# A change to a kernel

A Trainium2 kernel in raw Bass. Each change is traced through the code before it is run; then its result is given, and at the end why.

## The inputs

From the reference program:

~~~python
kernel_name = 'mk_gnn_ffn_d4_gnn_r32_3b1894'
~~~

The reference program's inputs, by name, type and shape:

~~~text
x: float32 [256, 768]
src: int32 [8192]
dst: int32 [8192]
edge_type_34: int32 [8192]
L0_gnn_W1: float32 [768, 6144]
L0_gnn_a_src1: float32 [8, 768]
L0_gnn_a_dst1: float32 [8, 768]
L0_gnn_b1: float32 [6144]
L0_gnn_W2: float32 [6144, 768]
L0_gnn_a_src2: float32 [1, 768]
L0_gnn_a_dst2: float32 [1, 768]
L0_gnn_b2: float32 [768]
L0_ffn_fc1_w: float32 [96, 768]
L0_ffn_fc1_b: float32 [96]
L0_ffn_fc2_w: float32 [768, 96]
L0_ffn_fc2_b: float32 [768]
L0_ffn_gate_pair: float32 [6, 2, 768]
L0_ffn_atom_in_w: float32 [5, 96, 768]
L0_ffn_atom_in_b: float32 [5, 96]
L0_ffn_atom_out_w: float32 [5, 768, 96]
L0_ffn_atom_out_b: float32 [5, 768]
L0_ffn_balance_bias: float32 [6, 2]
L1_gnn_W1: float32 [768, 6144]
L1_gnn_a_src1: float32 [8, 768]
L1_gnn_a_dst1: float32 [8, 768]
L1_gnn_b1: float32 [6144]
L1_gnn_W2: float32 [6144, 768]
L1_gnn_a_src2: float32 [1, 768]
L1_gnn_a_dst2: float32 [1, 768]
L1_gnn_b2: float32 [768]
L1_ffn_W1: float32 [512, 768]
L1_ffn_b1: float32 [512]
L1_ffn_W2: float32 [768, 512]
L1_ffn_b2: float32 [768]
L1_ffn_Wo: float32 [768, 768]
L1_ffn_bo: float32 [768]
L1_ffn_gamma: float32 [768]
L1_ffn_beta: float32 [768]
L2_gnn_W: float32 [768, 768]
L2_gnn_b: float32 [768]
L2_ffn_router_w: float32 [768, 8]
L2_ffn_router_b: float32 [8]
L2_ffn_w1: float32 [8, 768, 64]
L2_ffn_w2: float32 [8, 768, 64]
L2_ffn_w3: float32 [8, 64, 768]
L3_gnn_W_rel: float32 [34, 768, 768]
L3_gnn_W_root: float32 [768, 768]
L3_gnn_b_rgcn: float32 [768]
L3_gnn_W_gcn: float32 [768, 768]
L3_gnn_b_gcn: float32 [768]
L3_ffn_Wr: float32 [768, 8]
L3_ffn_br: float32 [8]
L3_ffn_W1: float32 [8, 768, 96]
L3_ffn_b1: float32 [8, 96]
L3_ffn_W2: float32 [8, 96, 768]
L3_ffn_b2: float32 [8, 768]
L3_ffn_ln_g: float32 [768]
L3_ffn_ln_b: float32 [768]
~~~

## The kernel

This version passes the check below. Parts that the changes do not touch are left out, as marked.

~~~python
from contextlib import ExitStack, contextmanager
import numpy as np
import concourse.bass as bass
from concourse import mybir
FP32 = mybir.dt.float32
BF16 = mybir.dt.bfloat16
FP32R = mybir.dt.float32r
INT32 = mybir.dt.int32
UINT32 = mybir.dt.uint32
ALU = mybir.AluOpType
ACT = mybir.ActivationFunctionType
AX = mybir.AxisListType
P = 128
N = 256
M = N // P
D = 768
K = D // P
E = 8192
ET = E // P
G = 4
RING = 3
HEADS = 8
REL = 34
HALF = D // 2
NONE = -1.0e30
LN_EPS = 1e-5
DUMP = REL * N
ROWS = DUMP + 2 * N
NCLS, ATOMS, FH = 6, 5, 96
INNER = 512
EXP2, HID2 = 8, 64
EXP3, HID3 = 8, 96
class Steps:
    def __init__(self, eng, sem):
        self.eng, self.sem, self.base, self.n = eng, sem, 0, 0
    def __call__(self, ins):
        ins.then_inc(self.sem, 1)
        self.n += 1
        self.eng.wait_ge(self.sem, self.base + self.n)
    @contextmanager
    def loop(self, first, last, each):
        before = self.n
        with self.eng.Fori(first, last) as i:
            self.base, self.n = (i - first) * each + before, 0
            yield i
            assert self.n == each, self.n
        self.base, self.n = 0, before + (last - first) * each
def gnn_ffn_kernel(nc, t):
    ctx = ExitStack()
    with ctx:
        def sb(name, shape, dt=FP32):
            return ctx.enter_context(nc.sbuf_tensor(name, shape, dt))
        def sem(name):
            return ctx.enter_context(nc.semaphore(name))
# ... lines 55 to 58 left out
        xT_hi = sb("xT_hi", [P, K, N], FP32R)
        xT_lo = sb("xT_lo", [P, K, N], FP32R)
        h_hi = sb("h_hi", [P, M, D], FP32R)
        h_lo = sb("h_lo", [P, M, D], FP32R)
        hid_hi = sb("hid_hi", [P, K, N], FP32R)
        hid_lo = sb("hid_lo", [P, K, N], FP32R)
# ... lines 65 to 93 left out
        first = sb("first", [P, G])
# ... lines 95 to 130 left out
        def batches(buf):
            return buf[:, 0:RING * G * N // 2].bitcast(BF16).rearrange("p (a g n) -> p a g n", a=RING, g=G)
        all_src, all_dst = batches(spare), batches(a_bc[:, :, :].rearrange("p a n -> p (a n)"))
        hrow = prob[0:FH + 1, 0, :]
        bank = [ctx.enter_context(nc.psum_tensor(f"bank{i}", [P, 512], FP32)) for i in range(8)]
        table = nc.dram_tensor("table", (ROWS, N), FP32, kind="Internal").ap()
# ... lines 137 to 140 left out
        w_used = sem("w_used")
# ... lines 142 to 154 left out
        ln_var, ln_std, ln_xn, ln_t, ln_high, ln_low = [sem("ln_" + s) for s in ("var", "std", "xn", "t", "high", "low")]
# ... lines 156 to 161 left out
        f_mm = [sem(f"ffn{s}_mm") for s in range(4)]
        f_act = [sem(f"ffn{s}_act") for s in range(4)]
        f_dve = [sem(f"ffn{s}_dve") for s in range(4)]
        g_mm, g_kept, g_high, g_low, g_out = [sem("gcn_" + s) for s in ("mm", "kept", "high", "low", "out")]
# ... lines 166 to 170 left out
        def nth(c):
            return c - 1 if c < C_GAT[1] else c - 3
        NTH_GAT = (0, 18)
        SHAPES = {C_FFN0: (P, (3, 3), (ATOMS + 1) * FH), C_FFN0 + 1: (FH + 1, (3, 3), D), C_FFN1: (P, (3, 3), INNER),
                  C_FFN1 + 1: (P, (3, 1), D), C_FFN2: (P, (3, 3), INNER), C_FFN2 + 1: (P, (3, 3), INNER),
                  C_FFN2 + 2: (P, (3, 1), D), C_FFN3 + 1: (HID3 + 1, (3, 3), D), C_FFN3 + 2: (HID3 + 1, (1, 1), D)}
        WHOLE = (P, (3, 3), D)
        def used(c):
            return c + 3
        NCONST = 7
        LD_MID = {1: 16 * 3, 2: 16 * 6, 3: 16 * 11}
        def row_tiles(dram, n):
            return dram.rearrange("(k p) n -> p k n", p=n)
        def flat(ap):
            return ap.rearrange("p a b -> p (a b)")
        NODE_BANKS = [[(3, 0, 512, 0), (5, 0, 256, 512)], [(6, 0, 512, 0), (7, 0, 256, 512)]]
        SUM_BANKS = [[(0, 0, 512, 0), (2, 0, 256, 512)], [(1, 0, 512, 0), (2, 256, 512, 512)]]
        HT3 = [[flat(ap[0:HID3 + 1, 2 * j:2 * j + 2, :]) for ap in (hid_hi, hid_lo)] for j in range(3)] + \
              [[ap[0:HID3 + 1, 0, 0:512] for ap in (h_hi, h_lo)]]
        ZT = [flat(ap[0:FH + 1, 2:6, :])[:, 0:ATOMS * P] for ap in (hid_hi, hid_lo)]
        REL_A = [alpha, prob]
        REL_T = [(hid_hi, hid_lo), (xT_hi, xT_lo)]
        block = ctx.enter_context(nc.Block())
        @block.sync
        def _(sp):
            sp.dma_start(x_sb[:, :, :], row_tiles(t["x"], P)).then_inc(ld_x, 16)
            for j, name in enumerate(("src", "dst", "edge_type_34")):
                sp.dma_start(edge_i[:, j, :], t[name]).then_inc(ld_edge, 16)
            def load(n, dram, shape=WHOLE):
                rows_, tiles, cols = shape
                even = rows_ - rows_ % 16
                for p in range(2):
                    part = row_tiles(dram, rows_)[:, p * tiles[0]:p * tiles[0] + tiles[p], :]
                    sp.wait_ge(w_high[p], n)
                    sp.wait_ge(w_low[p], n)
                    sp.dma_start(w_in[0:even, p, 0:tiles[p], 0:cols], part[0:even]).then_inc(w_full[p], 16)
                    if even < rows_:
                        sp.dma_start(w_in[even:rows_, p, 0:tiles[p], 0:cols], part[even:rows_]).then_inc(w_row[p], 16)
            def load_chunk(c, dram):
                load(nth(c), dram, SHAPES.get(c, WHOLE))
            def gat(layer):
                w1, w2, n0 = t[f"L{layer}_gnn_W1"], t[f"L{layer}_gnn_W2"], NTH_GAT[layer]
                load(n0 + 1, w1[:, 0:D])
                if layer == 0:
                    sp.wait_ge(zeroed, 1)
                    sp.dma_start(table.rearrange("(p t) n -> p t n", p=P),
                                 zrow[:, :].unsqueeze(1).to_broadcast([P, ROWS // P, N])).then_inc(cleared, 16)
                with sp.Fori(0, HEADS - 1) as h:
                    load(h * 2 + (n0 + 2), w1[:, bass.ds((h + 1) * D, D)])
                    load(h * 2 + (n0 + 3), w2[bass.ds(h * D, D), :])
                load(n0 + 2 * HEADS, w2[(HEADS - 1) * D:HEADS * D, :])
# ... lines 222 to 244 left out
        def _(pool):
# ... lines 246 to 249 left out
            pool.memset(hat[:, :], 1.0).then_inc(w_used, 2)
            pool.memset(first[:, :], 0.0).then_inc(b_taken, 1)
            for p in range(2):
                pool.memset(small[:, p:p + 1], 0.0).then_inc(w_high[p], 1)
# ... lines 254 to 266 left out
            def index(b):
                pool.wait_ge(e_added, b * (16 * G) + 16)
                pool.wait_ge(b_first, b + 1)
                step(pool.tensor_tensor(row_f[:, :], spill[:, bass.ds(b * G, G)], first[:, :], ALU.mult))
                step(pool.tensor_tensor(row_f[:, :], row_f[:, :], key[:, bass.ds(b * G, G)], ALU.add))
                pool.sem_inc(b_turn, 1)
                step(pool.tensor_copy(row_i[:, :], row_f[:, :]))
                pool.sem_inc(b_taken, 1)
            def add(b, g):
                pool.wait_ge(b_kept, b * 2 + (g // 2 + 1))
                pool.wait_ge(e_added, b * (16 * G) + (16 * g + 16))
                pool.sem_inc(b_turn, 1)
                pool.indirect_dma_start(
                    out=table, out_offset=bass.IndirectOffsetOnAxis(ap=row_i[:, g:g + 1], axis=0),
                    in_=rows[:, g, :], in_offset=None, compute_op=ALU.add).then_inc(e_added, 16)
            def batch(b):
                index(b)
                for g in range(G):
                    add(b, g)
            def gat(layer):
                c0, n0, b0 = C_GAT[layer], NTH_GAT[layer], layer * HEADS
                def head(h):
                    batch(h + (b0 - 1))
                with step.loop(1, HEADS - 1, 3) as h:
                    head(h)
                batch(HEADS - 2 + b0)
                batch(HEADS - 1 + b0)
# ... lines 294 to 296 left out
            pool.indirect_dma_start(
                out=table, out_offset=bass.IndirectOffsetOnAxis(ap=dump_i[:, :], axis=0),
                in_=zrow[:, :], in_offset=None, compute_op=ALU.add).then_inc(e_added, 16)
            for layer in range(2):
                gat(layer)
        @block.tensor
        def _(pe):
            def mm(out, lhsT, rhs, start=True, stop=True, **kw):
                return pe.matmul(out, lhsT, rhs, start=start, stop=stop, **kw)
            def mm3(outs, lhsT, start, stop, **kw):
                for a in range(2):
                    for out, rhs in outs:
                        for b in range(2 - a):
                            last = mm(out, lhsT[a], rhs[b], start and a + b == 0, stop and a == 1, **kw)
                return last
            def part(hi, lo, *idx):
                return hi[idx], lo[idx]
            def weights(n):
                for p in range(2):
                    pe.wait_ge(w_low[p], n + 1)
            def chunk(c):
                weights(nth(c))
            def seed(banks):
                for b in banks:
                    last = mm(bank[b][:, :], zero[:, 0:P], zero[:, :], True, False, skip_group_check=True)
                return last
            def transposed(i):
                for m in range(M):
                    pe.wait_ge(ln_xn, 2 * i + m + 1)
                    for j in range(3):
                        for k in (2 * j, 2 * j + 1):
                            last = pe.transpose(bank[3 + j][:, (k % 2) * N + m * P:(k % 2) * N + (m + 1) * P],
                                                xn[:, m, k * P:(k + 1) * P], ident[:, :])
                        if m == M - 1:
                            last.then_inc(ln_t, 1)
                pe.wait_ge(ln_low, 3 * i + 3)
            def nodes(m, banks, lhs, rhs):
                n = len(lhs)
                for k in range(n):
                    last = mm3([(bank[b][:, c0:c1], rhs(k, o, o + c1 - c0)) for (b, c0, c1, o) in banks[m]],
                               lhs[k], k == 0, k == n - 1)
                return last
            def add(m, lhs, rhs, end=False):
                n = len(lhs)
                for k in range(n):
                    last = mm3([(bank[b][:, c0:c1], rhs(k, o, o + c1 - c0)) for (b, c0, c1, o) in SUM_BANKS[m]],
                               lhs[k], False, end and k == n - 1, skip_group_check=True)
                return last
            def node_tile(hi, lo, m, ks):
                return [(hi[:, k, m * P:(m + 1) * P], lo[:, k, m * P:(m + 1) * P]) for k in range(ks)]
            def of_w(half, rows_=P):
                return lambda k, c0, c1: (w_hi[0:rows_, half, k, c0:c1], w_lo[0:rows_, half, k, c0:c1])
            def of_h(sm, c0, c1):
                return h_hi[:, sm, c0:c1], h_lo[:, sm, c0:c1]
            def batch_keys(b):
                pe.wait_ge(b_hot, b + 1)
                for g in range(G):
                    last = mm(bank[7][:, g * P:(g + 1) * P], ones[:, :], kdiag[:, g, :])
                last.then_inc(b_key, 1)
            def batch_rows(b, j, to=7):
                pe.wait_ge(b_same, b + 1)
                if j == 1 and to == 7:
                    pe.wait_ge(b_kept, b * 2 + 1)
                for g in range(2):
                    last = mm(bank[to][:, g * N:(g + 1) * N], same[:, 2 * j + g, :], osrc[:, 2 * j + g, :])
                last.then_inc(b_rows, 1)
            def spread(u):
                pe.wait_ge(scored, u + 1)
                for m in range(M):
                    last = mm(bank[7][:, m * P:(m + 1) * P], scal[:, m:m + 1].to_broadcast([P, P]), ident[:, :])
                last.then_inc(src_row, 1)
            def turn(u):
                pe.wait_ge(normed, u + 1)
                for sm in range(M):
                    for m in range(M):
                        last = pe.transpose(bank[7][:, sm * N + m * P:sm * N + (m + 1) * P], alpha[:, m, sm * P:(sm + 1) * P], ident[:, :])
                last.then_inc(aT_mm, 1)
            def parts_kept(u):
                pe.wait_ge(aT_low, u + 1)
                pe.wait_ge(h_low, u * 2 + 2)
            def gat(layer, between=lambda: None):
                c0, n0, b0 = C_GAT[layer], NTH_GAT[layer], layer * HEADS
                def up(h, n, first=False):
                    for m, banks in ((0, (5, 6)), (1, (3, 4))):
                        if not first:
                            pe.wait_ge(z_kept, (h + HEADS * layer) * 3 + (-2 if m == 0 else 0))
                        if m == 1:
                            between() if first else batch_rows(h + (b0 - 1), 0)
                        for k in range(K):
                            if m == 0 and k % 3 == 0:
                                pe.wait_ge(w_low[k // 3], n + 1)
                            last = mm3([(bank[banks[j]][:, 0:HALF], part(w_hi, w_lo, slice(0, P), 0, k, slice(j * HALF, (j + 1) * HALF)))
                                        for j in range(2)],
                                       part(xT_hi, xT_lo, slice(0, P), k, slice(m * P, (m + 1) * P)), k == 0, k == K - 1)
                        last.then_inc(*((h_mm, 1) if m == 0 else (w_used, 2 if first else 1)))
                    if not first:
                        batch_rows(h + (b0 - 1), 1)
                def down(h, n, i0, i1, last_head=False):
                    for i in range(i0, i1):
                        m, k = i // K, i % K
                        if m == 0 and k % 2 == 0:
                            pe.wait_ge(hid_low, (h + HEADS * layer) * 3 + (k // 2 + 1))
                        if m == 0 and k % 3 == 0:
                            pe.wait_ge(w_low[k // 3], n + 1)
                        last = mm3([(bank[b][:, c0_:c1], of_w(1)(k, o, o + c1 - c0_)) for (b, c0_, c1, o) in SUM_BANKS[m]],
                                   part(hid_hi, hid_lo, slice(0, P), k, slice(m * P, (m + 1) * P)), False,
                                   last_head and k == K - 1, skip_group_check=True)
                    if i1 == M * K:
                        last.then_inc(w_used, 2 if last_head else 1)
                def attend(h):
                    for j, b in enumerate((5, 3, 4)):
                        for k in (2 * j, 2 * j + 1):
                            for sm in range(M):
                                last = mm3([(bank[b][:, (k % 2) * N:(k % 2 + 1) * N], part(aT_hi, aT_lo, slice(0, P), sm))],
                                           of_h(sm, k * P, (k + 1) * P), sm == 0, sm == M - 1)
                        last.then_inc(att_mm, 1)
# ... lines 413 to 444 left out
            transposed(0)
            def count():
                def count_batch(b, a):
                    pe.wait_ge(e_hot, b + 1)
                    for g in range(G):
                        for m in range(M):
                            last = mm(bank[0][:, m * N:(m + 1) * N], all_dst[:, a, g, m * P:(m + 1) * P], all_src[:, a, g, :],
                                      False, False, skip_group_check=True)
                    last.then_inc(e_used, 1)
                with pe.Fori(0, ET // G // RING) as i:
                    for a in range(RING):
                        count_batch(i * RING + a, a)
                for a in range(ET // G % RING):
                    count_batch(ET // G // RING * RING + a, a)
                mm(bank[0][:, :], zero[:, 0:P], zero[:, :], False, True, skip_group_check=True).then_inc(e_cnt, 1)
            gat(0, count)
            transposed(1)
            chunk(C_FFN0)
            for k in range(K):
                last = mm3([(bank[3][0:FH, 0:N], part(xT_hi, xT_lo, slice(0, P), k))], of_w(0)(k, 0, FH), k == 0, k == K - 1)
            last.then_inc(f_mm[0], 1)
            for a in range(ATOMS):
                for k in range(K):
                    last = mm3([(bank[4][0:FH, a * NCLS:(a + 1) * NCLS], part(xT_hi, xT_lo, slice(0, P), k, slice(0, NCLS)))],
                               of_w(0)(k, (a + 1) * FH, (a + 2) * FH), k == 0, k == K - 1)
            last.then_inc(w_used, 1)
            pe.wait_ge(f_dve[0], 3)
            mm(bank[5][0:FH + 1, 0:2 * NCLS], ones[0:NCLS, 0:FH + 1], flat(wdiag[:, :, :])).then_inc(f_mm[0], 1)
            pe.wait_ge(f_dve[0], 7)
            chunk(C_FFN0 + 1)
            hid0 = [part(hid_hi, hid_lo, slice(0, FH + 1), 0, slice(m * P, (m + 1) * P)) for m in range(M)]
            nodes(0, NODE_BANKS, [hid0[0]] + [(ZT[0][:, d * P:(d + 1) * P], ZT[1][:, d * P:(d + 1) * P]) for d in range(ATOMS)],
                  of_w(1, FH + 1)).then_inc(f_mm[0], 1)
            nodes(1, NODE_BANKS, [hid0[1]], of_w(1, FH + 1)).then_inc(w_used, 1)
            transposed(2)
            gat(1)
            transposed(3)
            def columns(count, half, hi, lo, ks, first_bank, marks):
                for c in range(count):
                    for k in range(ks):
                        last = mm3([(bank[first_bank + c // 2][:, (c % 2) * N:(c % 2 + 1) * N], part(hi, lo, slice(0, P), k))],
                                   of_w(half)(k, c * P, (c + 1) * P), k == 0, k == ks - 1)
                    if c % 2:
                        last.then_inc(marks[c // 2], 1)
            chunk(C_FFN1)
            columns(INNER // P, 0, xT_hi, xT_lo, K, 3, (f_mm[1], w_used))
            pe.wait_ge(b_kept, 4 * HEADS)
            for sm in range(M):
                for m in range(M):
                    last = pe.transpose(bank[1][:, sm * N + m * P:sm * N + (m + 1) * P], cnt[:, 0, m, sm * P:(sm + 1) * P], ident[:, :])
            last.then_inc(e_cntT, 1)
            pe.wait_ge(f_dve[1], 2)
            chunk(C_FFN1 + 1)
            columns(K, 1, hid_hi, hid_lo, INNER // P, 5, (f_mm[1], f_mm[1], w_used))
            pe.wait_ge(f_dve[1], 5)
            chunk(C_FFN1 + 2)
            nodes(0, NODE_BANKS, node_tile(xT_hi, xT_lo, 0, K), of_w(0)).then_inc(f_mm[1], 1)
            nodes(1, NODE_BANKS, node_tile(xT_hi, xT_lo, 1, K), of_w(0)).then_inc(w_used, 1)
            def gcn(s, half, c):
                chunk(c)
                nodes(0, NODE_BANKS, node_tile(xT_hi, xT_lo, 0, K), of_w(half)).then_inc(g_mm, 1)
                nodes(1, NODE_BANKS, node_tile(xT_hi, xT_lo, 1, K), of_w(half)).then_inc(w_used, 1)
                pe.wait_ge(e_cntT_low, 1)
                pe.wait_ge(g_low, 2 * s + 2)
                for m in range(M):
                    nodes(m, NODE_BANKS, [part(cntT_hi, cntT_lo, slice(0, P), sm, slice(m * P, (m + 1) * P)) for sm in range(M)],
                          of_h).then_inc(g_out, 1)
            def router(s):
                pe.wait_ge(rw_low, s - 1)
                for m in range(M):
                    for k in range(K):
                        last = mm3([(bank[6][:, m * 8:(m + 1) * 8], part(rw_hi, rw_lo, slice(0, P), slice(k * 8, (k + 1) * 8)))],
                                   part(xT_hi, xT_lo, slice(0, P), k, slice(m * P, (m + 1) * P)), k == 0, k == K - 1)
                last.then_inc(f_mm[s], 1)
            transposed(4)
            gcn(0, 1, C_GCN2)
            transposed(5)
            router(2)
            for half, banks in ((0, (3, 4)), (1, (5, 7))):
                chunk(C_FFN2 + half)
                for m, b in enumerate(banks):
                    for k in range(K):
                        last = mm3([(bank[b][:, :], of_w(half)(k, 0, INNER))], part(xT_hi, xT_lo, slice(0, P), k, slice(m * P, (m + 1) * P)),
                                   k == 0, k == K - 1)
                last.then_inc(w_used, 1)
            pe.wait_ge(f_dve[2], 2)
            for j in range(2):
                for k in (2 * j, 2 * j + 1):
                    for m in range(M):
                        last = pe.transpose(bank[3 + j][:, (k % 2) * N + m * P:(k % 2) * N + (m + 1) * P],
                                            flat(neg_b[:, 2 * m:2 * m + 2, :])[:, k * P:(k + 1) * P], ident[:, :])
                last.then_inc(f_mm[2], 1)
            pe.wait_ge(f_dve[2], 4)
            chunk(C_FFN2 + 2)
            nodes(0, NODE_BANKS, node_tile(hid_hi, hid_lo, 0, INNER // P), of_w(0)).then_inc(f_mm[2], 1)
            nodes(1, NODE_BANKS, node_tile(hid_hi, hid_lo, 1, INNER // P), of_w(0)).then_inc(w_used, 1)
            transposed(6)
            seed((0, 1, 2))
            chunk(C_ROOT)
            add(0, node_tile(xT_hi, xT_lo, 0, K), of_w(1))
            add(1, node_tile(xT_hi, xT_lo, 1, K), of_w(1)).then_inc(w_used, 1)
            def turn_rel(r, half):
                pe.wait_ge(r_norm, r + 1)
                for sm in range(M):
                    for m in range(M):
                        last = pe.transpose(bank[7][:, sm * N + m * P:sm * N + (m + 1) * P], REL_A[half][:, m, sm * P:(sm + 1) * P], ident[:, :])
                last.then_inc(r_t, 1)
            def mean(r):
                pe.wait_ge(r_tlow, r + 1)
                for j in range(3):
                    for k in (2 * j, 2 * j + 1):
                        for sm in range(M):
                            last = mm3([(bank[3 + j][:, (k % 2) * N:(k % 2 + 1) * N], part(aT_hi, aT_lo, slice(0, P), sm))],
                                       of_h(sm, k * P, (k + 1) * P), sm == 0, sm == M - 1)
                    last.then_inc(r_mm, 1)
            def relation(r, half, ahead=True, end=False):
                if ahead:
                    turn_rel(r + 1, 1 - half)
                pe.wait_ge(r_low, r * 3 + 3)
                weights(r + nth(C_REL))
                add(0, node_tile(*REL_T[half], 0, K), of_w(half), end)
                if ahead:
                    mean(r + 1)
                add(1, node_tile(*REL_T[half], 1, K), of_w(half), end).then_inc(w_used, 1)
            turn_rel(0, 0)
            pe.wait_ge(x_low, 1)
# ... lines 571 to 580 left out
            chunk(C_FFN3)
            nodes(0, NODE_BANKS, node_tile(xT_hi, xT_lo, 0, K), of_w(1)).then_inc(f_mm[3], 1)
            pe.wait_ge(f_dve[3], 1)
            nodes(1, NODE_BANKS, node_tile(xT_hi, xT_lo, 1, K), of_w(1)).then_inc(w_used, 1)
            pe.wait_ge(f_dve[3], 3)
            for j in range(4):
                for e in (2 * j, 2 * j + 1):
                    for m in range(M):
                        last = pe.transpose(bank[3 + j][0:HID3 + 1, (e % 2) * N + m * P:(e % 2) * N + (m + 1) * P],
                                            ge[:, m, e, :], ident[:, :])
                last.then_inc(f_mm[3], 1)
            pe.wait_ge(f_dve[3], 7)
            chunk(C_FFN3 + 1)
# ... lines 594 to 599 left out
        def _(act):
# ... lines 601 to 606 left out
            act.dma_start(sbias[:, 10:16], t["L1_ffn_b2"]).then_inc(ld_const, 16)
            def row_bc(out, dram, mark):
                act.dma_start(out, dram.partition_broadcast(P)).then_inc(mark, 16)
            def load_heads(layer, h):
                for j, a in enumerate(("a_src1", "a_dst1")):
                    row_bc(a_bc[:, j, :], t[f"L{layer}_gnn_{a}"][bass.ds(h, 1), :].rearrange("a n -> (a n)"), ld_a)
            def load_last(layer):
                for j, a in enumerate(("a_src2", "a_dst2")):
                    row_bc(a_bc[:, j, :], t[f"L{layer}_gnn_{a}"][0, :], ld_a)
            def keep(out, ps, mark, func=ACT.Copy, **kw):
                act.activation(out, ps, func, **kw).then_inc(mark, 1)
            odd_rows = [0, 0]
            def high(n, free, half, shape=WHOLE):
                rows_, tiles, cols = shape
                act.wait_ge(w_used, free)
                for p in range(2):
                    act.wait_ge(w_full[p], n * 16)
                    if rows_ % 16:
                        odd_rows[p] += 16
                        act.wait_ge(w_row[p], odd_rows[p])
                    keep(w_hi[0:rows_, half, 3 * p:3 * p + tiles[p], 0:cols], w_in[0:rows_, p, 0:tiles[p], 0:cols], w_high[p])
            def high_chunk(c):
                high(nth(c), used(c - 2), c % 2, SHAPES.get(c, WHOLE))
            deviations = [0]
            def deviation(*tiles):
                for m in tiles:
                    deviations[0] += 1
                    act.wait_ge(ln_var, deviations[0])
                    keep(std[:, m:m + 1], mv[:, m, 1:2], ln_std, ACT.Sqrt, bias=LN_EPS)
            def transposed(i):
                for j in range(3):
                    act.wait_ge(ln_t, 3 * i + j + 1)
                    keep(flat(xT_hi[:, 2 * j:2 * j + 2, :]), bank[3 + j][:, :], ln_high)
            def attend(u, ahead):
                act.wait_ge(masked, u + 1)
                for m in range(M):
                    keep(prob[:, m, :], score[:, m, :], exped, ACT.Exp, bias=small[:, m:m + 1])
                ahead()
                act.wait_ge(aT_mm, u + 1)
                keep(flat(aT_hi[:, :, :]), bank[7][:, :], aT_high)
            def batch_rows(b, j, at=7):
                if j == 0:
                    act.wait_ge(e_added, b * (16 * G) + 16)
                act.wait_ge(b_rows, b * 2 + (j + 1))
                keep(flat(rows[:, 2 * j:2 * j + 2, :]), bank[at][:, :], b_kept)
            def gat(layer, after):
                c0, n0, b0 = C_GAT[layer], NTH_GAT[layer], layer * HEADS
                def head(h, ahead, first_head=False, last_head=False):
                    u = h + 9 * layer
                    for m, banks in ((0, (5, 6)), (1, (3, 4))):
                        if m == 0:
                            act.wait_ge(h_mm, h + (HEADS * layer + 1))
                        else:
                            act.wait_ge(w_used, h * 2 + used(c0))
                        for out, mark in ((h_sb, h_kept), (h_hi, h_high)):
                            for j in range(2):
                                keep(out[:, m, j * HALF:(j + 1) * HALF], bank[banks[j]][:, 0:HALF], mark)
                        if not first_head:
                            batch_rows(h + (b0 - 1), m)
                    if not last_head:
                        high(h * 2 + (n0 + 2), h * 2 + (c0 + 3), 0)
                    attend(u, ahead)
                    n2 = n0 + 2 * HEADS if last_head else h * 2 + (n0 + 3)
                    if last_head:
                        high(n2, h * 2 + (c0 + 4), 1)
                    a = (h + HEADS * layer) * 3
                    for j, b in enumerate((5, 3, 4)):
                        act.wait_ge(att_mm, a + (j + 1))
                        for k in (2 * j, 2 * j + 1):
                            last = act.activation(z_b[:, k, :], bank[b][:, (k % 2) * N:(k % 2 + 1) * N], ACT.Identity,
                                                  bias=b1_head[:, k:k + 1])
                        last.then_inc(z_kept, 1)
                    for j in range(3):
                        act.wait_ge(z_neg, a + (j + 1))
                        keep(neg_b[:, 2 * j:2 * j + 2, :], neg_b[:, 2 * j:2 * j + 2, :], z_exp, ACT.Exp)
                    if not last_head:
                        high(n2, h * 2 + (c0 + 4), 1)
                    for j in range(3):
                        act.wait_ge(elu, a + (j + 1))
                        keep(hid_hi[:, 2 * j:2 * j + 2, :], neg_b[:, 2 * j:2 * j + 2, :], hid_high)
                head(0, lambda: load_heads(layer, 1), first_head=True)
                with act.Fori(1, HEADS - 1) as h:
                    head(h, lambda: load_heads(layer, h + 1))
                head(HEADS - 1, lambda: load_last(layer), last_head=True)
                high(nth(c0 + 18), c0 + 17, 0, SHAPES.get(c0 + 18, WHOLE))
                act.wait_ge(w_used, used(c0 + 17))
                for out, mark in ((h_sb, h_kept), (h_hi, h_high)):
                    for m in range(M):
                        for (b, c0_, c1, o) in SUM_BANKS[m]:
                            keep(out[:, m, o:o + c1 - c0_], bank[b][:, c0_:c1], mark)
                attend(HEADS + 9 * layer, after)
                high_chunk(c0 + 19)
# ... lines 699 to 715 left out
            keep(gate[:, 24:26], gate[:, 22:24], f_act[0], ACT.Exp)
            act.wait_ge(f_mm[0], 1)
            keep(hrow[0:FH, :], bank[3][0:FH, 0:N], f_act[0], ACT.Gelu, bias=sbias[0:FH, 0:1])
            act.wait_ge(w_used, used(C_FFN0))
# ... lines 720 to 738 left out
            for c in range(INNER // P):
                act.wait_ge(*((f_mm[1], 1) if c < 2 else (w_used, used(C_FFN1))))
                for out in (z_b, hid_hi):
                    keep(out[:, c, :], bank[3 + c // 2][:, (c % 2) * N:(c % 2 + 1) * N], f_act[1], ACT.Relu,
# ... lines 743 to 748 left out
            for c in range(K):
                act.wait_ge(*((f_mm[1], 2 + c // 2) if c < 4 else (w_used, used(C_FFN1 + 1))))
                for out in (neg_b, xT_hi):
                    keep(out[:, c, :], bank[5 + c // 2][:, (c % 2) * N:(c % 2 + 1) * N], f_act[1], ACT.Identity,
# ... lines 753 to 756 left out
            def gcn(s, c):
                act.wait_ge(e_dinv, 1)
                for m in range(M):
                    act.wait_ge(*((g_mm, s + 1) if m == 0 else (w_used, used(c))))
                    for out, mark in ((h_sb, g_kept), (h_hi, g_high)):
                        for (b, c0, c1, o) in NODE_BANKS[m]:
                            keep(out[:, m, o:o + c1 - c0], bank[b][:, c0:c1], mark, scale=dinv[:, m:m + 1])
# ... lines 764 to 780 left out
            for j in range(2):
                act.wait_ge(f_mm[2], 2 + j)
                keep(flat(hid_hi[:, 2 * j:2 * j + 2, :]), bank[3 + j][:, :], f_act[2])
            high_chunk(C_ROOT)
            for m in range(M):
                act.wait_ge(*((f_mm[2], 4) if m == 0 else (w_used, used(C_FFN2 + 2))))
                for (b, c0, c1, o) in NODE_BANKS[m]:
                    keep(outb[:, m, o:o + c1 - c0], bank[b][:, c0:c1], f_act[2])
# ... lines 789 to 792 left out
            def load_counts(r, half):
                act.dma_start(ct[:, half, :, :], table[bass.ds(r * N, N), :].rearrange("(m p) n -> p m n", p=P))\
                   .then_inc(ld_ct[half], 16)
# ... lines 796 to 825 left out
            for j in range(4):
                act.wait_ge(f_mm[3], 3 + j)
                keep(HT3[j][0], bank[3 + j][0:HID3 + 1, :], f_act[3])
            deviation(0, 1)
        @block.vector
        def _(dve):
            step = Steps(dve, dve_step)
            add_, mul, mx = ALU.add, ALU.mult, ALU.max
            def tt(out, a, b, op):
                return dve.tensor_tensor(out, a, b, op)
            def ts(out, a, s1, op0, s2=None, op1=None):
                return dve.tensor_scalar(out, a, s1, s2, op0, op1) if op1 is not None else dve.tensor_scalar(out, a, s1, None, op0)
            def dot(out, a, b, acc, op0=mul, op1=add_):
                return dve.tensor_tensor_reduce(out=out, in0=a, in1=b, scale=1.0, scalar=0.0, op0=op0, op1=op1, accum_out=acc)
            def low_of(out, whole, high_, mark):
                tt(out, whole, high_.bitcast(FP32), ALU.subtract).then_inc(mark, 1)
            def low(n, half, shape=WHOLE):
                rows_, tiles, cols = shape
                for p in range(2):
                    dve.wait_ge(w_high[p], n + 1)
                    low_of(w_lo[0:rows_, half, 3 * p:3 * p + tiles[p], 0:cols], w_in[0:rows_, p, 0:tiles[p], 0:cols],
                           w_hi[0:rows_, half, 3 * p:3 * p + tiles[p], 0:cols], w_low[p])
            def low_chunk(c):
                low(nth(c), c % 2, SHAPES.get(c, WHOLE))
            moments_taken = [0]
            def moments(buf, m):
                for j in range(2):
                    last = dve.bn_stats(stats[:, m, j, :], buf[:, m, j * HALF:(j + 1) * HALF])
                step(last)
                dve.bn_aggr(mv[:, m, :], flat(stats[:, m, :, :])).then_inc(ln_var, 1)
                moments_taken[0] += 1
                dve.wait_ge(ln_std, moments_taken[0])
                step(dve.reciprocal(rstd[:, m:m + 1], std[:, m:m + 1]))
            def normalise(m):
                moments(x_sb, m)
                ts(xn[:, m, :], x_sb[:, m, :], mv[:, m, 0:1], ALU.subtract, rstd[:, m:m + 1], mul).then_inc(ln_xn, 1)
            def transposed(i):
                for j in range(3):
                    dve.wait_ge(ln_high, 3 * i + j + 1)
                    low_of(flat(xT_lo[:, 2 * j:2 * j + 2, :]), bank[3 + j][:, :], flat(xT_hi[:, 2 * j:2 * j + 2, :]), ln_low)
            def turned(i, bias=None):
                dve.wait_ge(ln_xn, 2 * i + 2)
                transposed(i)
                if bias is not None:
                    dve.wait_ge(ld_bias, 16 * (bias + 1))
                    for m in range(M):
                        last = tt(x_sb[:, m, :], x_sb[:, m, :], bias_bc[:, :], add_)
                    step(last)
            def scores(u, layer, ahead, together=False):
                dve.wait_ge(ld_a, u * 32 + 32)
                def h_parts(m):
                    dve.wait_ge(h_high, u * 4 + (2 * m + 2))
                    low_of(h_lo[:, m, :], h_sb[:, m, :], h_hi[:, m, :], h_low)
# ... lines 879 to 911 left out
            def batch_firsts(b):
                dve.wait_ge(b_key, b + 1)
                for g in range(G):
                    last = dve.tensor_scalar(same[:, g, :], bank[7][:, g * P:(g + 1) * P], key[:, bass.ds(b * G + g, 1)], None, ALU.is_equal)
                last.then_inc(b_same, 1)
                dve.wait_ge(b_same, b + 1)
                tt(kdiag[:, :, :], same[:, :, :], tril[:, :].unsqueeze(1).to_broadcast([P, G, P]), mul).then_inc(b_tri, 1)
                dve.wait_ge(b_tri, b + 1)
                dve.wait_ge(b_taken, b + 1)
                dve.tensor_reduce(first[:, :], kdiag[:, :, :], AX.X, mx).then_inc(b_first, 1)
            def gat(layer):
                c0, n0 = C_GAT[layer], NTH_GAT[layer]
                step(ts(flat(mask[:, :, :]), flat(cnt[:, layer, :, :]), 0.0, ALU.is_equal, NONE, mul))
                def head(h, first_head=False, last_head=False):
                    b = h + HEADS * layer
                    step(dve.tensor_copy(b1_head[:, :], b1c[:, layer, bass.ds(h * K, K)]))
                    scores(h + 9 * layer, layer, lambda: None if first_head or last_head else low(h * 2 + (n0 + 2), 0))
                    if first_head:
                        low(n0 + 2, 0)
                    for g in range(G):
                        dve.tensor_scalar(osrc[:, g, :], iota[:, :], edge_f[:, 0, bass.ds(b * G + g, 1)], None, ALU.is_equal)
                        last = dve.tensor_scalar(kdiag[:, g, :], ident[:, :], key[:, bass.ds(b * G + g, 1)], None, mul)
                    last.then_inc(b_hot, 1)
                    if last_head:
                        low(n0 + 2 * HEADS, 1)
                    a = (h + HEADS * layer) * 3
                    for j in range(3):
                        dve.wait_ge(z_kept, a + (j + 1))
                        ts(flat(neg_b[:, 2 * j:2 * j + 2, :]), flat(z_b[:, 2 * j:2 * j + 2, :]), 0.0, ALU.min).then_inc(z_neg, 1)
                    for j in range(3):
                        dve.wait_ge(z_exp, a + (j + 1))
                        dve.scalar_tensor_tensor(flat(neg_b[:, 2 * j:2 * j + 2, :]), flat(neg_b[:, 2 * j:2 * j + 2, :]), -1.0,
                                                 flat(z_b[:, 2 * j:2 * j + 2, :]), add_, mx).then_inc(elu, 1)
                    if not last_head:
                        batch_firsts(b)
                    for j in range(3):
                        dve.wait_ge(hid_high, a + (j + 1))
                        low_of(hid_lo[:, 2 * j:2 * j + 2, :], neg_b[:, 2 * j:2 * j + 2, :], hid_hi[:, 2 * j:2 * j + 2, :], hid_low)
                    if last_head:
                        batch_firsts(b)
                    else:
                        low(h * 2 + (n0 + 3), 1)
                head(0, first_head=True)
                with step.loop(1, HEADS - 1, 9 + layer) as h:
                    head(h)
                head(HEADS - 1, last_head=True)
                low_chunk(c0 + 18)
                scores(HEADS + 9 * layer, layer, lambda: None, together=True)
                low_chunk(c0 + 19)
                for m in range(M):
                    dve.wait_ge(att2_mm, 2 * layer + m + 1)
                    step(to_stream(m))
                    normalise(m)
            def to_stream(m):
                for (b, c0, c1, o) in NODE_BANKS[m]:
                    last = tt(x_sb[:, m, o:o + c1 - c0], x_sb[:, m, o:o + c1 - c0], bank[b][:, c0:c1], add_)
                return last
# ... lines 969 to 978 left out
            def one_hot(b, a):
                dve.wait_ge(e_used, b + 1)
                for g in range(G):
                    for j, out in ((0, all_src), (1, all_dst)):
                        last = dve.tensor_scalar(out[:, a, g, :], iota[:, :], edge_f[:, j, bass.ds(b * G + g, 1)], None, ALU.is_equal)
                last.then_inc(e_hot, 1)
# ... lines 985 to 1033 left out
            low_of(hid_lo[0:FH + 1, 0, :], hrow, hid_hi[0:FH + 1, 0, :], f_dve[0])
            dve.wait_ge(f_mm[0], 2)
            for d, n0, dn, s0, ds_, cnt_, r in [(3, 0, 2, 0, 1, 3, 0), (4, 1, 2, 0, 1, 3, 0)] + \
                    [(l, 2 * l, 1, 3, 1, 2, 1) for l in range(3)]:
# ... lines 1038 to 1043 left out
            low(NTH_GAT[1] + 1, 0)
            dve.wait_ge(f_mm[0], 3)
            step(to_stream(0))
            normalise(0)
# ... lines 1048 to 1052 left out
            def plus_beta():
                for m in range(M):
                    last = tt(x_sb[:, m, :], x_sb[:, m, :], beta_bc[:, :], add_)
                step(last)
            def affine_out(m, bias):
                for (b, c0, c1, o) in NODE_BANKS[m]:
                    if bias:
                        last = tt(h_sb[:, m, o:o + c1 - c0], bank[b][:, c0:c1], hbias_bc[:, o:o + c1 - c0], add_)
                    else:
                        last = dve.tensor_copy(h_sb[:, m, o:o + c1 - c0], bank[b][:, c0:c1])
                step(last)
                moments(h_sb, m)
                step(dve.scalar_tensor_tensor(h_sb[:, m, :], h_sb[:, m, :], mv[:, m, 0:1], gamma_bc[:, :], ALU.subtract, mul))
                return dve.scalar_tensor_tensor(x_sb[:, m, :], h_sb[:, m, :], rstd[:, m:m + 1], x_sb[:, m, :], mul, add_)
# ... lines 1067 to 1082 left out
            for m in range(M):
                dve.wait_ge(*((f_mm[1], 4) if m == 0 else (w_used, used(C_FFN1 + 2))))
                step(affine_out(m, True))
                normalise(m)
            def gcn_low(s):
                for m in range(M):
                    dve.wait_ge(g_kept, 4 * s + 2 * m + 2)
                    dve.wait_ge(g_high, 4 * s + 2 * m + 2)
                    low_of(h_lo[:, m, :], h_sb[:, m, :], h_hi[:, m, :], g_low)
                dve.wait_ge(rw_high, s + 1)
                low_of(rw_lo[:, :], rw[:, :], rw_hi[:, :], rw_low)
            def gcn_out(s):
                for m in range(M):
                    dve.wait_ge(g_out, 2 * s + m + 1)
                    for (b, c0, c1, o) in NODE_BANKS[m]:
                        xs = x_sb[:, m, o:o + c1 - c0]
                        last = dve.scalar_tensor_tensor(xs, bank[b][:, c0:c1], dinv[:, m:m + 1], xs, mul, add_)
                    step(last)
                    normalise(m)
# ... lines 1102 to 1107 left out
            def bc(ap):
                return ap.to_broadcast([P, M, 8])
            i8 = iota8[:, :].unsqueeze(1).to_broadcast([P, M, 8])
            def first_max(p, o):
                step(dve.tensor_reduce(lg[:, o, :, 0], lg[:, p, :, :], AX.X, mx))
                step(tt(lg[:, o + 1, :, :], lg[:, p, :, :], bc(lg[:, o, :, 0:1]), ALU.is_equal))
                step(tt(lg[:, o + 1, :, :], lg[:, o + 1, :, :], i8, mul))
                step(dve.tensor_reduce(lg[:, o + 2, :, 0], lg[:, o + 1, :, :], AX.X, ALU.min))
                step(tt(lg[:, o + 3, :, :], i8, bc(lg[:, o + 2, :, 0:1]), ALU.is_equal))
            def route(s):
                dve.wait_ge(f_mm[s], 1)
                step(tt(lg[:, 0, :, :], bank[6][:, 0:M * 8].rearrange("p (m e) -> p m e", m=M),
                        rb[:, :].unsqueeze(1).to_broadcast([P, M, 8]), add_))
                step(dve.tensor_reduce(lg[:, 15, :, 0], lg[:, 0, :, :], AX.X, mx))
                tt(lg[:, 1, :, :], lg[:, 0, :, :], bc(lg[:, 15, :, 0:1]), ALU.subtract).then_inc(f_dve[s], 1)
                dve.wait_ge(f_act[s], 1)
                step(dve.tensor_reduce(lg[:, 15, :, 1], lg[:, 2, :, :], AX.X, add_))
                step(dve.reciprocal(lg[:, 15, :, 2], lg[:, 15, :, 1]))
                step(tt(lg[:, 3, :, :], lg[:, 2, :, :], bc(lg[:, 15, :, 2:3]), mul))
# ... lines 1127 to 1150 left out
            def shares(half, landed):
                dve.wait_ge(ld_ct[half], landed)
                step(dve.tensor_reduce(small[:, 0:M], ct[:, half, :, :], AX.X, add_))
                step(ts(small[:, 2:4], small[:, 0:M], 1.0, mx))
                step(dve.reciprocal(small[:, 4:6], small[:, 2:4]))
                for m in range(M):
                    last = ts(REL_A[half][:, m, :], ct[:, half, m, :], small[:, 4 + m:5 + m], mul)
                last.then_inc(r_norm, 1)
# ... lines 1159 to 1192 left out
            for m in range(M):
                dve.wait_ge(*((f_mm[3], 2) if m == 0 else (w_used, used(C_FFN3))))
                for (b, c0, c1, o) in NODE_BANKS[m]:
                    last = tt(h_sb[:, m, o:o + c1 - c0], bank[b][:, c0:c1], hbias_bc[:, o:o + c1 - c0], add_)
# ... lines 1197 to 1208 left out
            for m in range(M):
                dve.wait_ge(w_used, used(C_FFN3 + 1 + m))
                affine_out(m, False).then_inc(out_ready, 1)
                dve.wait_ge(out_ready, m + 1)
def kernel(**inputs):
# ... lines 1214 to 1217 left out
    def put(name, v):
        arrays[name] = np.ascontiguousarray(v)
# ... lines 1220 to 1248 left out
    for name, v in arrays.items():
        t[name] = nc.dram_tensor(name, v.shape, mybir.dt.from_np(v.dtype), kind="ExternalInput").ap()
    t["out"] = nc.dram_tensor("out", (N, D), FP32, kind="ExternalOutput").ap()
# ... lines 1252 to 1255 left out
~~~

## The check

Each version is built for the chip and then run in the instruction-level simulator with its race detector on. The run must end, and the outputs must be finite and agree with the reference within bounds. A version can fail by a data race, a semaphore race, a deadlock, NaN or inf, wrong values, a read of memory that it has not written, or a refusal by the build. The simulator fills memory that was never written with NaN and refuses most reads of bytes that still belong to an earlier tile.

## Change 1, to the kernel above

~~~diff
--- before.py
+++ after.py
@@ -185,6 +185,7 @@
             return ap.rearrange("p a b -> p (a b)")
         NODE_BANKS = [[(3, 0, 512, 0), (5, 0, 256, 512)], [(6, 0, 512, 0), (7, 0, 256, 512)]]
         SUM_BANKS = [[(0, 0, 512, 0), (2, 0, 256, 512)], [(1, 0, 512, 0), (2, 256, 512, 512)]]
+        TURNED = [(1, 2, 3), (2, 5, 4), (0, 1, 2), (2, 5, 4), (0, 1, 2), (0, 1, 2), (3, 4, 5), (4, 6, 7), (0, 1, 2)]
         HT3 = [[flat(ap[0:HID3 + 1, 2 * j:2 * j + 2, :]) for ap in (hid_hi, hid_lo)] for j in range(3)] + \
               [[ap[0:HID3 + 1, 0, 0:512] for ap in (h_hi, h_lo)]]
         ZT = [flat(ap[0:FH + 1, 2:6, :])[:, 0:ATOMS * P] for ap in (hid_hi, hid_lo)]
@@ -325,20 +326,26 @@
                     pe.wait_ge(ln_xn, 2 * i + m + 1)
                     for j in range(3):
                         for k in (2 * j, 2 * j + 1):
-                            last = pe.transpose(bank[3 + j][:, (k % 2) * N + m * P:(k % 2) * N + (m + 1) * P],
+                            last = pe.transpose(bank[TURNED[i][j]][:, (k % 2) * N + m * P:(k % 2) * N + (m + 1) * P],
                                                 xn[:, m, k * P:(k + 1) * P], ident[:, :])
                         if m == M - 1:
                             last.then_inc(ln_t, 1)
-                pe.wait_ge(ln_low, 3 * i + 3)
-            def nodes(m, banks, lhs, rhs):
+            def pair(mark, before, k):
+                if k % 2 == 0:
+                    pe.wait_ge(mark, before + k // 2 + 1)
+            def nodes(m, banks, lhs, rhs, mark=None, before=0):
                 n = len(lhs)
                 for k in range(n):
+                    if mark is not None:
+                        pair(mark, before, k)
                     last = mm3([(bank[b][:, c0:c1], rhs(k, o, o + c1 - c0)) for (b, c0, c1, o) in banks[m]],
                                lhs[k], k == 0, k == n - 1)
                 return last
-            def add(m, lhs, rhs, end=False):
+            def add(m, lhs, rhs, end=False, mark=None, before=0):
                 n = len(lhs)
                 for k in range(n):
+                    if mark is not None:
+                        pair(mark, before, k)
                     last = mm3([(bank[b][:, c0:c1], rhs(k, o, o + c1 - c0)) for (b, c0, c1, o) in SUM_BANKS[m]],
                                lhs[k], False, end and k == n - 1, skip_group_check=True)
                 return last
@@ -385,6 +392,8 @@
                         for k in range(K):
                             if m == 0 and k % 3 == 0:
                                 pe.wait_ge(w_low[k // 3], n + 1)
+                            if m == 0 and first:
+                                pair(ln_low, 6 * layer, k)
                             last = mm3([(bank[banks[j]][:, 0:HALF], part(w_hi, w_lo, slice(0, P), 0, k, slice(j * HALF, (j + 1) * HALF)))
                                         for j in range(2)],
                                        part(xT_hi, xT_lo, slice(0, P), k, slice(m * P, (m + 1) * P)), k == 0, k == K - 1)
@@ -461,6 +470,7 @@
             transposed(1)
             chunk(C_FFN0)
             for k in range(K):
+                pair(ln_low, 3, k)
                 last = mm3([(bank[3][0:FH, 0:N], part(xT_hi, xT_lo, slice(0, P), k))], of_w(0)(k, 0, FH), k == 0, k == K - 1)
             last.then_inc(f_mm[0], 1)
             for a in range(ATOMS):
@@ -479,30 +489,30 @@
             transposed(2)
             gat(1)
             transposed(3)
-            def columns(count, half, hi, lo, ks, first_bank, marks):
+            def columns(count, half, hi, lo, ks, first_bank, marks, mark, before):
                 for c in range(count):
                     for k in range(ks):
+                        if c == 0:
+                            pair(mark, before, k)
                         last = mm3([(bank[first_bank + c // 2][:, (c % 2) * N:(c % 2 + 1) * N], part(hi, lo, slice(0, P), k))],
                                    of_w(half)(k, c * P, (c + 1) * P), k == 0, k == ks - 1)
                     if c % 2:
                         last.then_inc(marks[c // 2], 1)
             chunk(C_FFN1)
-            columns(INNER // P, 0, xT_hi, xT_lo, K, 3, (f_mm[1], w_used))
+            columns(INNER // P, 0, xT_hi, xT_lo, K, 3, (f_mm[1], w_used), ln_low, 9)
             pe.wait_ge(b_kept, 4 * HEADS)
             for sm in range(M):
                 for m in range(M):
                     last = pe.transpose(bank[1][:, sm * N + m * P:sm * N + (m + 1) * P], cnt[:, 0, m, sm * P:(sm + 1) * P], ident[:, :])
             last.then_inc(e_cntT, 1)
-            pe.wait_ge(f_dve[1], 2)
             chunk(C_FFN1 + 1)
-            columns(K, 1, hid_hi, hid_lo, INNER // P, 5, (f_mm[1], f_mm[1], w_used))
-            pe.wait_ge(f_dve[1], 5)
+            columns(K, 1, hid_hi, hid_lo, INNER // P, 5, (f_mm[1], f_mm[1], w_used), f_dve[1], 0)
             chunk(C_FFN1 + 2)
-            nodes(0, NODE_BANKS, node_tile(xT_hi, xT_lo, 0, K), of_w(0)).then_inc(f_mm[1], 1)
+            nodes(0, NODE_BANKS, node_tile(xT_hi, xT_lo, 0, K), of_w(0), f_dve[1], 2).then_inc(f_mm[1], 1)
             nodes(1, NODE_BANKS, node_tile(xT_hi, xT_lo, 1, K), of_w(0)).then_inc(w_used, 1)
             def gcn(s, half, c):
                 chunk(c)
-                nodes(0, NODE_BANKS, node_tile(xT_hi, xT_lo, 0, K), of_w(half)).then_inc(g_mm, 1)
+                nodes(0, NODE_BANKS, node_tile(xT_hi, xT_lo, 0, K), of_w(half), ln_low, 12 + 9 * s).then_inc(g_mm, 1)
                 nodes(1, NODE_BANKS, node_tile(xT_hi, xT_lo, 1, K), of_w(half)).then_inc(w_used, 1)
                 pe.wait_ge(e_cntT_low, 1)
                 pe.wait_ge(g_low, 2 * s + 2)
@@ -513,6 +523,8 @@
                 pe.wait_ge(rw_low, s - 1)
                 for m in range(M):
                     for k in range(K):
+                        if m == 0:
+                            pair(ln_low, 15 + 9 * (s - 2), k)
                         last = mm3([(bank[6][:, m * 8:(m + 1) * 8], part(rw_hi, rw_lo, slice(0, P), slice(k * 8, (k + 1) * 8)))],
                                    part(xT_hi, xT_lo, slice(0, P), k, slice(m * P, (m + 1) * P)), k == 0, k == K - 1)
                 last.then_inc(f_mm[s], 1)
@@ -534,14 +546,13 @@
                         last = pe.transpose(bank[3 + j][:, (k % 2) * N + m * P:(k % 2) * N + (m + 1) * P],
                                             flat(neg_b[:, 2 * m:2 * m + 2, :])[:, k * P:(k + 1) * P], ident[:, :])
                 last.then_inc(f_mm[2], 1)
-            pe.wait_ge(f_dve[2], 4)
             chunk(C_FFN2 + 2)
-            nodes(0, NODE_BANKS, node_tile(hid_hi, hid_lo, 0, INNER // P), of_w(0)).then_inc(f_mm[2], 1)
+            nodes(0, NODE_BANKS, node_tile(hid_hi, hid_lo, 0, INNER // P), of_w(0), f_dve[2], 2).then_inc(f_mm[2], 1)
             nodes(1, NODE_BANKS, node_tile(hid_hi, hid_lo, 1, INNER // P), of_w(0)).then_inc(w_used, 1)
             transposed(6)
             seed((0, 1, 2))
             chunk(C_ROOT)
-            add(0, node_tile(xT_hi, xT_lo, 0, K), of_w(1))
+            add(0, node_tile(xT_hi, xT_lo, 0, K), of_w(1), mark=ln_low, before=18)
             add(1, node_tile(xT_hi, xT_lo, 1, K), of_w(1)).then_inc(w_used, 1)
             def turn_rel(r, half):
                 pe.wait_ge(r_norm, r + 1)
@@ -636,7 +647,7 @@
             def transposed(i):
                 for j in range(3):
                     act.wait_ge(ln_t, 3 * i + j + 1)
-                    keep(flat(xT_hi[:, 2 * j:2 * j + 2, :]), bank[3 + j][:, :], ln_high)
+                    keep(flat(xT_hi[:, 2 * j:2 * j + 2, :]), bank[TURNED[i][j]][:, :], ln_high)
             def attend(u, ahead):
                 act.wait_ge(masked, u + 1)
                 for m in range(M):
@@ -862,7 +873,7 @@
             def transposed(i):
                 for j in range(3):
                     dve.wait_ge(ln_high, 3 * i + j + 1)
-                    low_of(flat(xT_lo[:, 2 * j:2 * j + 2, :]), bank[3 + j][:, :], flat(xT_hi[:, 2 * j:2 * j + 2, :]), ln_low)
+                    low_of(flat(xT_lo[:, 2 * j:2 * j + 2, :]), bank[TURNED[i][j]][:, :], flat(xT_hi[:, 2 * j:2 * j + 2, :]), ln_low)
             def turned(i, bias=None):
                 dve.wait_ge(ln_xn, 2 * i + 2)
                 transposed(i)
~~~

### Trace

1. The hunks in order.
- `TURNED` names three PSUM banks for each LN transpose i = 0..8.
- PE `transposed(i)` writes `bank[TURNED[i][j]]` and loses its closing `ln_low >= 3i+3`. `pair`, `nodes` and `add` gain a staged wait.
- `up` waits on `ln_low` from 6*layer when `first`. FFN0 starts from 3.
- `columns` takes mark and base: (`ln_low`, 9) and (`f_dve[1]`, 0). `nodes` of FFN1+2 uses (`f_dve[1]`, 2).
- `gcn(s)` starts from 12+9s, `router(s)` from 15+9(s-2), FFN2+2 from (`f_dve[2]`, 2), the root `add` from 18.
- ACT and DVE `transposed` read the same `TURNED` banks.

2. Do the bases match? `low_of(..., ln_low)` increments three times per i, so pair j is ready at 3i+j+1. `pair` asks before + k//2 + 1. i=0 uses base 0, i=1 base 3, i=2 base 6*1, i=3 base 9, i=4 `gcn(0)` 12, i=5 `router(2)` 15, i=6 root 18. With s=1 and s=3 the last bases are 21 and 24, for i=7 and i=8. The calls for 7 and 8 are in the omitted lines 571-580; the base is right if they keep that order. For K=6 the waits at k=0,2,4 end at 3i+3, the old value.

3. Does staging expose an unwritten operand? DVE writes `xT_lo[:, 2*j:2*j+2]` after `ln_high >= 3i+j+1`, so `ln_low` covers both halves of tiles k=2j and 2j+1. The second operand tile and later columns run after k=4 has waited. `columns` waits only at `c == 0`, and the c=0 loop finishes all k first. Nothing is read early.

4. i=0, banks 1,2,3. `up` m=0 writes 5,6; ACT and DVE read 1,2,3. Its k=4 wait is `ln_low >= 3`. Then `count` uses bank 0, and m=1 writes 3,4. Bank 3 is free by then. Bank 0, which `count` accumulates with start False, is left out of the triple. The seed that prepares it is in an omitted part of PE code and the diff does not alter it.

5. i=1, banks 2,5,4. Layer 0's second attention leaves results in 3,5 and 6,7. The m=0 transposes wait `ln_xn >= 3`, after `step(to_stream(0))` has read 3 and 5. DVE may still read 6,7 for m=1, and neither is in the triple. FFN0's first product goes to bank 3 at `ln_low >= 4`, no transposed bank. Bank 4 is rewritten by the atom loop only after `ln_low >= 6`. The bank choice holds there.

6. i=2, banks 0,1,2, then `gat(1)`. FFN0 outputs sit in 3,5,6,7; `to_stream` frees 5 by `ln_xn` 5 and 6 by 6. `up` writes 5,6, with waits 7, 8, 9, then 3,4. Would a `seed((0,1,2))` inside `gat` collide with unfinished reads? Its place is in the omitted lines 413-444. In layer 0, `count` needs bank 0 inside `up(first)`, so the seed for the head sums must follow `count`, hence follow the k=4 wait. The same code serves layer 1.

7. Last batch of a layer: `batch_rows(b, j, to=7)` takes another bank at some omitted call. The PE wait `b_kept, 4 * HEADS` before `bank[1]` suggests a low bank. Neither i=1 nor i=3 touches bank 0 or 1. i=2 follows `f_dve[0] >= 7`, and DVE's FFN0 work depends on ACT's Gelu. The omitted ACT lines decide whether the keep precedes it.

8. i=3, banks 2,5,4. `columns` with first bank 3 writes 3 for c=0,1 and 4 for c=2,3. Bank 3 was read before `ln_xn` 7; bank 4 waits on 12. The second `columns` opens bank 5 after 12 also.

9. FFN1, staged `f_dve[1]`. Formerly 2 then 5, now 1,2 then 3,4,5, fitting two pairs of `hid` and three of `xT`. `nodes(0)` writes banks 3 and 5 at `f_dve[1] >= 3`. Bank 5 holds only columns 0 and 1, whose ACT reads into `neg_b` and `xT_hi` feed that first low. Bank 3's readers finished by 2. `nodes(1)` writes 6,7 after 5. The DVE low lines are omitted; the old totals fit this granularity.

10. i=4, banks 0,1,2. Bank 1 received the `cnt` transposes signalled by `e_cntT`, and before the change it was next written by `seed` after i=6. The new j=1 transpose writes it after `ln_xn >= 9`; `e_cntT_low` is waited later, in `gcn`. Is the bank read by then? DVE's `normalise(0)` needs `ln_std` from ACT, so both engines have passed everything ahead of FFN1's last moments. The reads of bank 1 must lie in omitted ACT lines 743-756 and DVE lines 1067-1082 for that to cover them; PE produces `e_cntT` between the two `columns` calls, where those parts stand. The printed lines show no later reader, and none of `gcn`, `gcn_low` or `gcn_out` reads bank 1. This remains the exposed place.

11. i=5, banks 0,1,2. `gcn(0)` waited `ln_low >= 15`, so the i=4 readers are done. Bank 6 in `router(2)` was freed by `gcn_out` before `ln_xn` 12. FFN2 uses 3,4,5,7, after `router` has waited 18.

12. FFN2+2. Bank 3 is overwritten at `f_dve[2] >= 3`. `route` gives one, the wait for 2 precedes the transposes, and 3 and 4 correspond to the two lows of `hid`. Pair 0 came from bank 3 itself, so its readers are finished. Bank 4 is not written. `nodes(1)` follows 4.

13. i=6, banks 3,4,5, the former choice. `seed((0,1,2))` now runs before `ln_low` 21, but its banks were last read at 18, waited in `router(2)`. `add(0)` writes 0,2 while i=6 readers use 3,4,5. `mean` comes after 21.

14. i=7, banks 4,6,7. Bank 7's relation transposes were read by `r_tlow`, bank 4's means by `r_low`. Sums in 0,1,2 stay untouched while DVE reads m=1. `gcn(1)` opens 3,5, then 6,7 after 24. i=8 uses 0,1,2 after the sums are consumed.

15. Moved waits cannot form a cycle: each waits for DVE work that needs only transposes already issued. PE matmuls complete in program order (the Trainium skill, TensorE page), so `ln_t` still guards `xT` reuse. New transposes are fp32 into full fp32 banks, which is legal. PSUM collisions count by bank and quadrant (PSUM page), and that was the test applied above.

16. The forecast is a pass. The riskiest new access is the i=4 transpose into bank 1, closed by `pe.wait_ge(ln_xn, 2 * i + m + 1)` through ACT's `ln_std`, given that the omitted `cntT` reads precede FFN1's final moments. If they do not, a data race on bank 1 would come first.

Verdict before the run: it passes the check (chance of passing: 77 in 100).

### Result

The version passed the check. It also gave the right result on a Trainium2 chip.

## Why change 1 passed

A near version failed with a data race:

~~~text
PsumBankConflict: PSUM bank conflict (core 0): PE WRITE(bank5) and the earlier Activation READ(bank5) both use PSUM bank 5, partitions 0-31, and nothing orders them: the earlier instruction is Activation instruction #303 and engine PE is only synchronized with Activation instructions through #301.
Prior Instruction I-3680 : ACT Activation wait:S[ln_t]>=9 out=[dt.float32r@xT_hi_set+1024:[[1536, 128], [1, 512]]] in=[dt.float32@bank5_set:[[512, 128], [1, 512]], 0, 1, 0] func=ActivationFunctionType.Copy  update:S[ln_high]++1
[cut]
~~~

From that version to this one:

~~~diff
--- before.py
+++ after.py
@@ -186,4 +186,5 @@
         NODE_BANKS = [[(3, 0, 512, 0), (5, 0, 256, 512)], [(6, 0, 512, 0), (7, 0, 256, 512)]]
         SUM_BANKS = [[(0, 0, 512, 0), (2, 0, 256, 512)], [(1, 0, 512, 0), (2, 256, 512, 512)]]
+        TURNED = [(1, 2, 3), (2, 5, 4), (0, 1, 2), (2, 5, 4), (0, 1, 2), (0, 1, 2), (3, 4, 5), (4, 6, 7), (0, 1, 2)]
         HT3 = [[flat(ap[0:HID3 + 1, 2 * j:2 * j + 2, :]) for ap in (hid_hi, hid_lo)] for j in range(3)] + \
               [[ap[0:HID3 + 1, 0, 0:512] for ap in (h_hi, h_lo)]]
@@ -326,5 +327,5 @@
                     for j in range(3):
                         for k in (2 * j, 2 * j + 1):
-                            last = pe.transpose(bank[3 + j][:, (k % 2) * N + m * P:(k % 2) * N + (m + 1) * P],
+                            last = pe.transpose(bank[TURNED[i][j]][:, (k % 2) * N + m * P:(k % 2) * N + (m + 1) * P],
                                                 xn[:, m, k * P:(k + 1) * P], ident[:, :])
                         if m == M - 1:
@@ -647,5 +648,5 @@
                 for j in range(3):
                     act.wait_ge(ln_t, 3 * i + j + 1)
-                    keep(flat(xT_hi[:, 2 * j:2 * j + 2, :]), bank[3 + j][:, :], ln_high)
+                    keep(flat(xT_hi[:, 2 * j:2 * j + 2, :]), bank[TURNED[i][j]][:, :], ln_high)
             def attend(u, ahead):
                 act.wait_ge(masked, u + 1)
@@ -873,5 +874,5 @@
                 for j in range(3):
                     dve.wait_ge(ln_high, 3 * i + j + 1)
-                    low_of(flat(xT_lo[:, 2 * j:2 * j + 2, :]), bank[3 + j][:, :], flat(xT_hi[:, 2 * j:2 * j + 2, :]), ln_low)
+                    low_of(flat(xT_lo[:, 2 * j:2 * j + 2, :]), bank[TURNED[i][j]][:, :], flat(xT_hi[:, 2 * j:2 * j + 2, :]), ln_low)
             def turned(i, bias=None):
                 dve.wait_ge(ln_xn, 2 * i + 2)
~~~

The easiest place to break is i=2, just before `gat(1)`. With `first`, `up` opens banks 5 and 6 at m=0 after only `pair(ln_low, 6 * layer, k)`, which is `ln_low` >= 7 at k=0. That covers pair j=0 only; pairs 1 and 2 may still be being read from their PSUM banks.

In the near version pair j sat in `bank[3 + j]`, so pair 2 was in bank 5. The message names that read: wait `ln_t` >= 9 = 3*2+2+1, input bank 5, output `xT_hi` +1024 = tile 4 of 256. PE was synchronized only through Activation #301, while the read is #303. That fits the k=0 wait, reached through DVE's `ln_low`. The writing matmul is not printed; it is likely `up`'s first one. The w_low wait does not help: `low(NTH_GAT[1] + 1, 0)` stands before `normalise(0)` on DVE.

`TURNED[2] = (0, 1, 2)` takes pair 2 out of bank 5. Banks 3 and 4 follow after the k=4 wait for 9. PE, ACT and DVE all index the same table. The PSUM page supplies the rule: two engines must not access one bank and quadrant at once, at any address, so a new write needs the earlier reader ordered before it.

The trace in hindsight. The forecast was right. Step 6 decided it: it has the triple 0,1,2, `up` on 5,6 and the waits 7, 8, 9, but it does not say that pair 2 in bank 5 would race. Step 16 ranked bank 1 at i=4 as riskiest instead.

Step 15 is false in "each waits for DVE work that needs only transposes already issued": the five `f_dve[1]` waits (1 to 5) need results of `columns` matmuls and ACT's keeps. Those matmuls are issued earlier on PE, so no cycle follows.

Steps 4, 6, 7, 9 and 10 leaned on left-out lines: the seeds, the last batch's bank, the FFN1 lows and the `cntT` reads. The pass settles those doubts for the simulator, and the chip run gave the right result.

To carry over. When one full wait is split into per-pair waits, check every PSUM bank the consumer's first matmuls write against the banks from which the later pairs are still being read.
